# Splitting the first Wq chunk load, and moving the score products ahead of the Wv wait and to the end of the TensorE loop

A Trainium2 kernel in raw Bass, reviewed for correctness before it was run.

## The reference

~~~python
import numpy as np
import jax
import jax.numpy as jnp
def _softmax(x, axis=-1):
    return jax.nn.softmax(x, axis=axis)
def _gelu(x):
    return jax.nn.gelu(x, approximate=True)
def _silu(x):
    return jax.nn.silu(x)
def _sigmoid(x):
    return jax.nn.sigmoid(x)
def _layernorm(x, axis=-1, eps=1e-05):
    m = jnp.mean(x, axis=axis, keepdims=True)
    v = jnp.var(x, axis=axis, keepdims=True)
    return (x - m) / jnp.sqrt(v + eps)
def _scatter_add(tgt, idx, src, axis=0):
    return tgt.at[idx].add(src)
def _segment_sum(src, seg, n):
    return jax.ops.segment_sum(src, seg, n)
kernel_name = 'mk_xattn_seq_d1_seqx_r2_31fe16'
def setup_inputs(seed: int=0):
    np.random.seed(seed)
    _w = jnp.asarray
    def _rec_inputs():
        import jax
        import jax.numpy as jnp
        _rk = jax.random.key(seed)
        x = -0.000125 + 0.9999 * jax.random.normal(jax.random.fold_in(_rk, 1), (16, 256, 512), jnp.float32)
        _lenS = 256 - jax.random.randint(jax.random.fold_in(_rk, 7), (16,), 0, max(1, 256 // 4) + 1, jnp.int32)
        _lenS2 = 256 - jax.random.randint(jax.random.fold_in(_rk, 8), (16,), 0, max(1, 256 // 4) + 1, jnp.int32)
        _ctx_1024P = jax.random.normal(jax.random.fold_in(_rk, 11), (16, 16, 512), jnp.float32)
        _ctx_1024c = jax.random.dirichlet(jax.random.fold_in(_rk, 511), 0.3 * jnp.ones((16,), jnp.float32), (16, 256))
        _ctx_1024t = jnp.einsum('bsk,bkd->bsd', _ctx_1024c, _ctx_1024P)
        _ctx_1024t = _ctx_1024t * jax.lax.rsqrt(jnp.mean(jnp.square(_ctx_1024t)) + 1e-12) * 0.953939
        ctx_1024 = -1.52775e-05 + 0.999936 * (_ctx_1024t + 0.3 * jax.random.normal(jax.random.fold_in(_rk, 611), (16, 256, 512), jnp.float32))
        return (x, ctx_1024)
    x, ctx_1024 = _rec_inputs()
    def _L0_xattn_setup():
        import jax, jax.numpy as jnp
        import numpy as np
        EMB = 512
        key = jax.random.key(seed)
        ks = jax.random.split(key, 8)
        B, Lq, Lk, D = (16, 1024, 1024, EMB)
        scale = 1.0 / np.sqrt(D)
        return {'text_embeds': jax.random.normal(ks[0], (B, Lq, D), jnp.float32), 'step_embeds': jax.random.normal(ks[1], (B, Lk, D), jnp.float32), 'Wq': jax.random.normal(ks[2], (D, D), jnp.float32) * scale, 'bq': jnp.zeros((D,), jnp.float32), 'Wk': jax.random.normal(ks[3], (D, D), jnp.float32) * scale, 'bk': jnp.zeros((D,), jnp.float32), 'Wv': jax.random.normal(ks[4], (D, D), jnp.float32) * scale, 'bv': jnp.zeros((D,), jnp.float32)}
    _L0_xattn_all = _L0_xattn_setup()
    _L0_xattn_in = {k: v for k, v in _L0_xattn_all.items() if k in ('Wq', 'bq', 'Wk', 'bk', 'Wv', 'bv')}
    del _L0_xattn_all
    return {'x': x, 'ctx_1024': ctx_1024, 'L0_xattn_Wq': _L0_xattn_in['Wq'], 'L0_xattn_bq': _L0_xattn_in['bq'], 'L0_xattn_Wk': _L0_xattn_in['Wk'], 'L0_xattn_bk': _L0_xattn_in['bk'], 'L0_xattn_Wv': _L0_xattn_in['Wv'], 'L0_xattn_bv': _L0_xattn_in['bv']}
def reference(x, ctx_1024, L0_xattn_Wq, L0_xattn_bq, L0_xattn_Wk, L0_xattn_bk, L0_xattn_Wv, L0_xattn_bv):
    import jax
    import jax.numpy as jnp
    def _L0_xattn_ref(text_embeds, step_embeds, Wq, bq, Wk, bk, Wv, bv):
        import jax, jax.numpy as jnp
        import numpy as np
        EMB = 512
        Q = jnp.einsum('bqd,de->bqe', text_embeds, Wq) + bq
        K = jnp.einsum('bkd,de->bke', step_embeds, Wk) + bk
        V = jnp.einsum('bkd,de->bke', step_embeds, Wv) + bv
        scores = jnp.einsum('bqe,bke->bqk', Q, K)
        attn = jax.nn.softmax(scores, axis=-1)
        out = jnp.einsum('bqk,bke->bqe', attn, V)
        return out + text_embeds
    x = _L0_xattn_ref(x, ctx_1024, L0_xattn_Wq, L0_xattn_bq, L0_xattn_Wk, L0_xattn_bk, L0_xattn_Wv, L0_xattn_bv)
    return x
_drawn_inputs = setup_inputs
def setup_inputs(seed=0):
    import zlib
    import numpy as np
    out = dict(_drawn_inputs(seed))
    spreads = {'L0_xattn_bq': (0.0, 0.1), 'L0_xattn_bk': (0.0, 0.1), 'L0_xattn_bv': (0.0, 0.1)}
    factors = {}
    for name, (base, spread) in spreads.items():
        noise = np.random.default_rng([zlib.crc32(name.encode()), seed]).standard_normal(out[name].shape)
        drawn = base * np.exp(spread * noise) if base else spread * noise
        out[name] = jnp.asarray(drawn.astype(out[name].dtype))
    for name, factor in factors.items():
        out[name] = (out[name] * factor).astype(out[name].dtype)
    return out
~~~

## The kernel before

This version passed the check below.

~~~python
from contextlib import ExitStack
import concourse.bass as bass
from concourse import mybir
F32 = mybir.dt.float32
F32R = mybir.dt.float32r
ALU = mybir.AluOpType
ACT = mybir.ActivationFunctionType
AX_X = mybir.AxisListType.X
P = 128
PB = 2
def xattn_program(nc, x, xT, cT, WqT, WkT, Wv, bq, bk, bv, out):
    B, L, D = x.shape
    PAIRS = B // PB
    DC = D // P
    LT = L // P
    COLS = PB * L
    TILES = PB * LT
    assert COLS == 512 and D == 512 and DC == TILES == 4 and LT == 2
    with ExitStack() as ctx:
        def sb(name, shape, dt=F32):
            return ctx.enter_context(nc.sbuf_tensor(name, shape, dt))
        def sem(name):
            return ctx.enter_context(nc.semaphore(name))
        wk_raw = sb("wk_raw", [P, DC, D])
        wk_hi, wk_lo = sb("wk_hi", [P, DC, D], F32R), sb("wk_lo", [P, DC, D], F32R)
        wv_hi, wv_lo = sb("wv_hi", [P, DC, D], F32R), sb("wv_lo", [P, DC, D], F32R)
        m_hi, m_lo = sb("m_hi", [P, DC, D], F32R), sb("m_lo", [P, DC, D], F32R)
        x_raw = sb("x_raw", [P, DC, COLS])
        x_hi, x_lo = sb("x_hi", [P, DC, COLS], F32R), sb("x_lo", [P, DC, COLS], F32R)
        c_raw = sb("c_raw", [P, DC, COLS])
        c_hi, c_lo = sb("c_hi", [P, DC, COLS], F32R), sb("c_lo", [P, DC, COLS], F32R)
        t_hi, t_lo = sb("t_hi", [P, DC, COLS], F32R), sb("t_lo", [P, DC, COLS], F32R)
        v_hi, v_lo = sb("v_hi", [P, TILES, D], F32R), sb("v_lo", [P, TILES, D], F32R)
        probs = sb("probs", [P, PB, LT, L])
        pT_hi, pT_lo = sb("pT_hi", [P, PB, LT, L], F32R), sb("pT_lo", [P, PB, LT, L], F32R)
        x_rows = sb("x_rows", [P, TILES, D])
        x_bv = sb("x_bv", [P, TILES, D])
        out_rows = sb("out_rows", [P, TILES, D])
        bv_rows = sb("bv_rows", [P, D])
        u_rows = sb("u_rows", [P, D])
        u_parts = sb("u_parts", [P, D])
        tv_parts = sb("tv_parts", [P, D])
        scaled = sb("scaled", [P, 2, D])
        unused = sb("unused", [P, D])
        bq_col, bk_col = sb("bq_col", [P, DC]), sb("bk_col", [P, DC])
        bqbk = sb("bqbk", [P, DC])
        tbias = sb("tbias", [P, DC])
        r0 = sb("r0", [P, 1])
        r_rows = sb("r_rows", [P, TILES])
        negmax = sb("negmax", [P, TILES])
        exp_bias = sb("exp_bias", [P, TILES])
        rowsum = sb("rowsum", [P, TILES])
        inv_sum = sb("inv_sum", [P, TILES])
        ident = sb("ident", [P, P])
        ones = sb("ones", [P, P])
        wq_raw, wv_raw = x_bv, out_rows
        wq_hi, wq_lo = v_hi, v_lo
        main = [ctx.enter_context(nc.psum_tensor(f"main{k}", [P, 512], F32)) for k in range(4)]
        score = [ctx.enter_context(nc.psum_tensor(f"score{b}", [P, LT, L], F32)) for b in range(PB)]
        probT = [ctx.enter_context(nc.psum_tensor(f"probT{b}", [P, LT, L], F32)) for b in range(PB)]
        m_bank = [score[0], score[1], probT[0], probT[1]]
        wk_loaded = [sem(f"wk_loaded{c}") for c in range(DC)]
        wq_loaded = [sem(f"wq_loaded{c}") for c in range(DC)]
        bqk_loaded, bv_loaded = sem("bqk_loaded"), sem("bv_loaded")
        x_loaded, c_loaded, rows_loaded = sem("x_loaded"), sem("c_loaded"), sem("rows_loaded")
        out_rows_moved = sem("out_rows_moved")
        wk_hi_done, wq_hi_done, wv_hi_done, m_hi_done = sem("wk_hi_done"), sem("wq_hi_done"), sem("wv_hi_done"), sem("m_hi_done")
        wk_lo_done, wq_lo_done, wv_lo_done, m_lo_done = sem("wk_lo_done"), sem("wq_lo_done"), sem("wv_lo_done"), sem("m_lo_done")
        x_hi_done, c_hi_done, t_hi_done, v_hi_done, pT_hi_done = (
            sem("x_hi_done"), sem("c_hi_done"), sem("t_hi_done"), sem("v_hi_done"), sem("pT_hi_done"))
        x_lo_done, c_lo_done, pT_lo_done = sem("x_lo_done"), sem("c_lo_done"), sem("pT_lo_done")
        main_drained = sem("main_drained")
        m_done, t_done, v_done, s_done, pT_done, o_done = (
            sem("m_done"), sem("t_done"), sem("v_done"), sem("s_done"), sem("pT_done"), sem("o_done"))
        tv_parts_done, tv_sums, u_sums, bias_copied = sem("tv_parts_done"), sem("tv_sums"), sem("u_sums"), sem("bias_copied")
        max_done, exp_bias_done, exp_done, inv_done, r_done = (
            sem("max_done"), sem("exp_bias_done"), sem("exp_done"), sem("inv_done"), sem("r_done"))
        ident_zero, consts_done, pool_step, parts_done, x_bv_done = (
            sem("ident_zero"), sem("consts_done"), sem("pool_step"), sem("parts_done"), sem("x_bv_done"))
        def drained_v(j, k):
            return j * 12 + (TILES + k + 1)
        def drained_t_next(j, k):
            return j * 12 + (2 * TILES + k + 1)
        def drained_o(j, k):
            return j * 12 + (3 * TILES + k + 1)
        def steps_of(engine, n):
            return nc.Fori(0, n, engines=[engine.engine], hint_back_edge=True)
        def rows_of(dram, j):
            return dram[bass.ds(j * PB, PB)].rearrange("b (p t) d -> p b (t d)", t=LT)
        def sb_rows(tensor):
            return tensor[:, :, :].rearrange("p (b t) d -> p b (t d)", b=PB)
        block = ctx.enter_context(nc.Block())
        @block.sync
        def _(sp):
            for c in range(DC):
                sp.dma_start(wk_raw[:, c, :], WkT[c]).then_inc(wk_loaded[c], 16)
                sp.dma_start(wq_raw[:, c, :], WqT[c]).then_inc(wq_loaded[c], 16)
                if c == 1:
                    sp.dma_start(bq_col[:, :], bq).then_inc(bqk_loaded, 16)
                    sp.dma_start(bk_col[:, :], bk).then_inc(bqk_loaded, 16)
            sp.dma_start(x_raw[:, :, :], xT[0]).then_inc(x_loaded, 16)
            sp.dma_start(c_raw[:, :, :], cT[0]).then_inc(c_loaded, 16)
            sp.dma_start(wv_raw[:, :, :], Wv.rearrange("(c p) e -> p c e", p=P)).then_inc(out_rows_moved, 16)
            sp.dma_start(sb_rows(x_rows), rows_of(x, 0)).then_inc(rows_loaded, 16)
            sp.dma_start(bv_rows[:, :], bv.to_broadcast([P, D])).then_inc(bv_loaded, 16)
            sp.wait_ge(x_lo_done, DC)
            sp.dma_start(x_raw[:, :, :], xT[1]).then_inc(x_loaded, 16)
            sp.wait_ge(c_lo_done, DC)
            sp.dma_start(c_raw[:, :, :], cT[1]).then_inc(c_loaded, 16)
            sp.wait_ge(x_bv_done, TILES)
            sp.wait_ge(r_done, TILES)
            sp.dma_start(sb_rows(x_rows), rows_of(x, 1)).then_inc(rows_loaded, 16)
            def store(b, j, drained):
                sp.wait_ge(main_drained, drained)
                sp.dma_start(rows_of(out, j)[:, b], sb_rows(out_rows)[:, b]).then_inc(out_rows_moved, 16)
            with steps_of(sp, PAIRS - 2) as j:
                sp.wait_ge(x_lo_done, j * DC + 2 * DC)
                sp.dma_start(x_raw[:, :, :], xT[bass.ds(j + 2, 1)].rearrange("a p c q -> p (a c) q")).then_inc(x_loaded, 16)
                sp.wait_ge(c_lo_done, j * DC + 2 * DC)
                sp.dma_start(c_raw[:, :, :], cT[bass.ds(j + 2, 1)].rearrange("a p c q -> p (a c) q")).then_inc(c_loaded, 16)
                for b in range(PB):
                    store(b, j, drained_o(j, b * LT + LT - 1))
                sp.wait_ge(x_bv_done, j * TILES + 2 * TILES)
                sp.wait_ge(r_done, j * TILES + 2 * TILES)
                sp.dma_start(sb_rows(x_rows), rows_of(x, j + 2)).then_inc(rows_loaded, 16)
            for b in range(PB):
                store(b, PAIRS - 2, drained_o(PAIRS - 2, b * LT + LT - 1))
            for k in range(TILES):
                sp.wait_ge(main_drained, drained_t_next(PAIRS - 1, k))
                b, t = k // LT, k % LT
                sp.dma_start(rows_of(out, PAIRS - 1)[:, b, t * D:(t + 1) * D], out_rows[:, k, :]).then_inc(out_rows_moved, 16)
            sp.wait_ge(out_rows_moved, 16 + 16 * (B - PB) + 16 * TILES)
        @block.gpsimd
        def _(pool):
            pool.memset(ident[:, :], 0.0).then_inc(ident_zero, 1)
            pool.memset(ones[:, :], 1.0).then_inc(consts_done, 1)
            pool.wait_ge(ident_zero, 1)
            pool.affine_select(out=ident[:, :], in_=ident[:, :], compare_op=ALU.not_equal, fill=1.0, base=0,
                               pattern=[[-1, P]], channel_multiplier=1).then_inc(consts_done, 1)
            pool.wait_ge(bqk_loaded, 32)
            steps = [0]
            def step(ins):
                steps[0] += 1
                ins.then_inc(pool_step, 1)
            for c in range(DC):
                pool.wait_ge(wq_loaded[c], 16)
                if c == 0:
                    step(pool.tensor_scalar(u_parts[:, :], wq_raw[:, c, :], bk_col[:, c:c + 1], None, ALU.mult))
                else:
                    step(pool.tensor_scalar(scaled[:, c % 2, :], wq_raw[:, c, :], bk_col[:, c:c + 1], None, ALU.mult))
                    pool.wait_ge(pool_step, steps[0])
                    step(pool.tensor_tensor(u_parts[:, :], u_parts[:, :], scaled[:, c % 2, :], ALU.add))
            pool.wait_ge(pool_step, steps[0])
            pool.tensor_tensor(bqbk[:, :], bq_col[:, :], bk_col[:, :], ALU.mult).then_inc(parts_done, 1)
            def residual(j):
                pool.wait_ge(rows_loaded, j * 16 + 16)
                for t in range(TILES):
                    pool.tensor_tensor(x_bv[:, t, :], x_rows[:, t, :], bv_rows[:, :], ALU.add).then_inc(x_bv_done, 1)
            pool.wait_ge(bv_loaded, 16)
            pool.wait_ge(wq_lo_done, DC)
            residual(0)
            with steps_of(pool, PAIRS - 1) as j:
                pool.wait_ge(main_drained, drained_o(j, TILES - 1))
                residual(j + 1)
        @block.scalar
        def _(act):
            def hi_of(hi, raw, done):
                nc.scalar.copy(hi, raw).then_inc(done, 1)
            for c in range(DC):
                act.wait_ge(wk_loaded[c], 16)
                hi_of(wk_hi[:, c, :], wk_raw[:, c, :], wk_hi_done)
                act.wait_ge(wq_loaded[c], 16)
                hi_of(wq_hi[:, c, :], wq_raw[:, c, :], wq_hi_done)
            act.wait_ge(x_loaded, 16)
            for c in range(DC):
                hi_of(x_hi[:, c, :], x_raw[:, c, :], x_hi_done)
            for k in range(DC):
                act.wait_ge(m_done, k + 1)
                hi_of(m_hi[:, k, :], m_bank[k][:], m_hi_done)
            act.wait_ge(c_loaded, 16)
            for c in range(DC):
                hi_of(c_hi[:, c, :], c_raw[:, c, :], c_hi_done)
            def t_hi_of(k):
                nc.scalar.activation(t_hi[:, k, :], main[k][:, :], ACT.Identity,
                                     bias=tbias[:, k:k + 1]).then_inc(t_hi_done, 1)
            act.wait_ge(out_rows_moved, 16)
            for c in range(DC):
                hi_of(wv_hi[:, c, :], wv_raw[:, c, :], wv_hi_done)
            act.wait_ge(bias_copied, 1)
            for k in range(DC):
                act.wait_ge(t_done, k + 1)
                t_hi_of(k)
            def exponentials(j, b):
                act.wait_ge(exp_bias_done, j * TILES + (b * LT + LT))
                for t in range(LT):
                    n = b * LT + t
                    nc.scalar.activation(probs[:, b, t, :], score[b][:, t, :], ACT.Exp, bias=exp_bias[:, n:n + 1],
                                         accum_out=rowsum[:, n:n + 1]).then_inc(exp_done, 1)
            def values_hi(j, k):
                act.wait_ge(v_done, j * TILES + (k + 1))
                hi_of(v_hi[:, k, :], main[k][:, :], v_hi_done)
            def probs_hi(j, b):
                act.wait_ge(pT_done, j * PB + (b + 1))
                hi_of(pT_hi[:, b, :, :], probT[b][:, :, :], pT_hi_done)
            def softmax_and_values(j):
                exponentials(j, 0)
                exponentials(j, 1)
                values_hi(j, 0)
                values_hi(j, 1)
                probs_hi(j, 0)
                values_hi(j, 2)
                probs_hi(j, 1)
                values_hi(j, 3)
            with steps_of(act, PAIRS - 1) as j:
                act.wait_ge(x_loaded, j * 16 + 32)
                act.wait_ge(t_done, j * DC + DC)
                for c in range(DC):
                    hi_of(x_hi[:, c, :], x_raw[:, c, :], x_hi_done)
                softmax_and_values(j)
                act.wait_ge(c_loaded, j * 16 + 32)
                for k in range(DC):
                    hi_of(c_hi[:, k, :], c_raw[:, k, :], c_hi_done)
                    act.wait_ge(t_done, j * DC + (DC + k + 1))
                    t_hi_of(k)
            softmax_and_values(PAIRS - 1)
        @block.vector
        def _(dve):
            def lo_of(lo, raw, hi, done):
                nc.vector.tensor_tensor(lo, raw, hi.bitcast(F32), ALU.subtract).then_inc(done, 1)
            for c in range(DC):
                dve.wait_ge(wk_hi_done, c + 1)
                lo_of(wk_lo[:, c, :], wk_raw[:, c, :], wk_hi[:, c, :], wk_lo_done)
                dve.wait_ge(wq_hi_done, c + 1)
                lo_of(wq_lo[:, c, :], wq_raw[:, c, :], wq_hi[:, c, :], wq_lo_done)
            for c in range(DC):
                dve.wait_ge(x_hi_done, c + 1)
                lo_of(x_lo[:, c, :], x_raw[:, c, :], x_hi[:, c, :], x_lo_done)
            dve.wait_ge(bqk_loaded, 32)
            nc.vector.tensor_scalar(tv_parts[:, :], wk_raw[:, 0, :], bq_col[:, 0:1], None, ALU.mult).then_inc(tv_parts_done, 1)
            for c in range(1, DC):
                dve.wait_ge(tv_parts_done, c)
                nc.vector.scalar_tensor_tensor(out=tv_parts[:, :], in0=wk_raw[:, c, :], scalar=bq_col[:, c:c + 1],
                                               in1=tv_parts[:, :], op0=ALU.mult, op1=ALU.add).then_inc(tv_parts_done, 1)
            for k in range(DC):
                dve.wait_ge(m_hi_done, k + 1)
                lo_of(m_lo[:, k, :], m_bank[k][:], m_hi[:, k, :], m_lo_done)
            for c in range(DC):
                dve.wait_ge(c_hi_done, c + 1)
                lo_of(c_lo[:, c, :], c_raw[:, c, :], c_hi[:, c, :], c_lo_done)
            dve.wait_ge(tv_sums, 1)
            nc.vector.tensor_copy(tbias[:, :], score[1][:, 0, 0:DC]).then_inc(bias_copied, 1)
            for c in range(DC):
                dve.wait_ge(wv_hi_done, c + 1)
                lo_of(wv_lo[:, c, :], wv_raw[:, c, :], wv_hi[:, c, :], wv_lo_done)
            def t_lo_of(k):
                nc.vector.scalar_tensor_tensor(out=t_lo[:, k, :], in0=main[k][:, :], scalar=tbias[:, k:k + 1],
                                               in1=t_hi[:, k, :].bitcast(F32), op0=ALU.add,
                                               op1=ALU.subtract).then_inc(main_drained, 1)
            def r_of(n, before):
                dve.wait_ge(r_done, before)
                nc.vector.tensor_tensor_reduce(out=unused[:, :], in0=x_rows[:, n, :], in1=u_rows[:, :], scale=1.0,
                                               scalar=r0[:, 0:1], op0=ALU.mult, op1=ALU.add,
                                               accum_out=r_rows[:, n:n + 1]).then_inc(r_done, 1)
            for k in range(DC):
                dve.wait_ge(t_hi_done, k + 1)
                t_lo_of(k)
            dve.wait_ge(u_sums, 1)
            nc.vector.reduce_sum(r0[:, :], probT[0][:, 0, 0:DC], AX_X).then_inc(bias_copied, 1)
            nc.vector.tensor_copy(u_rows[:, :].rearrange("p (a b) -> p a b", a=LT), probT[1][:, :, :]).then_inc(bias_copied, 1)
            dve.wait_ge(rows_loaded, 16)
            dve.wait_ge(bias_copied, 3)
            for n in range(TILES):
                r_of(n, n)
            def maxima(j, b):
                dve.wait_ge(s_done, j * PB + (b + 1))
                nc.vector.tensor_reduce(negmax[:, b * LT:(b + 1) * LT], score[b][:, :, :], AX_X, ALU.max,
                                        negate=True).then_inc(max_done, 1)
                dve.wait_ge(max_done, j * PB + (b + 1))
                dve.wait_ge(r_done, j * TILES + TILES)
                for n in range(b * LT, (b + 1) * LT):
                    nc.vector.tensor_scalar(exp_bias[:, n:n + 1], negmax[:, n:n + 1], r_rows[:, n:n + 1],
                                            r_rows[:, n:n + 1], ALU.subtract, ALU.add).then_inc(exp_bias_done, 1)
            def values_lo(j, k):
                dve.wait_ge(v_hi_done, j * TILES + (k + 1))
                lo_of(v_lo[:, k, :], main[k][:, :], v_hi[:, k, :], main_drained)
            def probs_lo(j, b):
                dve.wait_ge(pT_hi_done, j * PB + (b + 1))
                lo_of(pT_lo[:, b, :, :], probT[b][:, :, :], pT_hi[:, b, :, :], pT_lo_done)
            def next_x_lo(j, c):
                dve.wait_ge(x_hi_done, j * DC + (DC + c + 1))
                lo_of(x_lo[:, c, :], x_raw[:, c, :], x_hi[:, c, :], x_lo_done)
            def inverse_sums(j):
                dve.wait_ge(exp_done, j * TILES + TILES)
                nc.vector.reciprocal(inv_sum[:, :], rowsum[:, :]).then_inc(inv_done, 1)
            def outputs(j):
                dve.wait_ge(inv_done, j + 1)
                dve.wait_ge(x_bv_done, j * TILES + TILES)
                dve.wait_ge(out_rows_moved, j * (16 * PB) + 16)
                for k in range(TILES):
                    dve.wait_ge(o_done, j * TILES + (k + 1))
                    nc.vector.scalar_tensor_tensor(out=out_rows[:, k, :], in0=main[k][:, :], scalar=inv_sum[:, k:k + 1],
                                                   in1=x_bv[:, k, :], op0=ALU.mult,
                                                   op1=ALU.add).then_inc(main_drained, 1)
            with steps_of(dve, PAIRS - 1) as j:
                maxima(j, 0)
                next_x_lo(j, 0)
                maxima(j, 1)
                values_lo(j, 0)
                next_x_lo(j, 1)
                values_lo(j, 1)
                next_x_lo(j, 2)
                probs_lo(j, 0)
                values_lo(j, 2)
                next_x_lo(j, 3)
                probs_lo(j, 1)
                values_lo(j, 3)
                inverse_sums(j)
                dve.wait_ge(rows_loaded, j * 16 + 32)
                for k in range(DC):
                    dve.wait_ge(c_hi_done, j * DC + (DC + k + 1))
                    lo_of(c_lo[:, k, :], c_raw[:, k, :], c_hi[:, k, :], c_lo_done)
                    r_of(k, j * TILES + (TILES + k))
                    dve.wait_ge(t_hi_done, j * DC + (DC + k + 1))
                    t_lo_of(k)
                outputs(j)
            j = PAIRS - 1
            maxima(j, 0)
            maxima(j, 1)
            values_lo(j, 0)
            values_lo(j, 1)
            probs_lo(j, 0)
            values_lo(j, 2)
            probs_lo(j, 1)
            values_lo(j, 3)
            inverse_sums(j)
            outputs(j)
        @block.tensor
        def _(pe):
            def product(dst, a_hi, a_lo, b_hi, b_lo, first, last):
                nc.tensor.matmul(dst, a_hi, b_hi, start=first, stop=False)
                nc.tensor.matmul(dst, a_hi, b_lo, start=False, stop=False)
                return nc.tensor.matmul(dst, a_lo, b_hi, start=False, stop=last)
            def cols(k):
                return slice(k * P, (k + 1) * P)
            for c in range(DC):
                pe.wait_ge(wk_lo_done, c + 1)
                pe.wait_ge(wq_lo_done, c + 1)
                for k in range(DC):
                    mm = product(m_bank[k][:], wq_hi[:, c, cols(k)], wq_lo[:, c, cols(k)],
                                 wk_hi[:, c, :], wk_lo[:, c, :], c == 0, c == DC - 1)
                    if c == DC - 1:
                        mm.then_inc(m_done, 1)
            pe.wait_ge(x_lo_done, DC)
            for c in range(DC):
                pe.wait_ge(m_lo_done, c + 1)
                for k in range(DC):
                    mm = product(main[k][:, :], m_hi[:, c, cols(k)], m_lo[:, c, cols(k)],
                                 x_hi[:, c, :], x_lo[:, c, :], c == 0, c == DC - 1)
                    if c == DC - 1:
                        mm.then_inc(t_done, 1)
                if c == 1:
                    pe.wait_ge(consts_done, 2)
                    pe.wait_ge(tv_parts_done, DC)
                    for k in range(DC):
                        mm = nc.tensor.matmul(score[1][:, 0, k:k + 1], tv_parts[:, cols(k)], ones[:, 0:1],
                                              start=True, stop=True)
                    mm.then_inc(tv_sums, 1)
            pe.wait_ge(parts_done, 1)
            nc.tensor.matmul(probT[0][:, 0, 0:DC], ones[:, :], bqbk[:, :], start=True, stop=True)
            nc.tensor.matmul(probT[1][:], ones[:, :], u_parts[:, :], start=True, stop=True).then_inc(u_sums, 1)
            def scores(j):
                pe.wait_ge(c_lo_done, j * DC + DC)
                for b in range(PB):
                    for t in range(LT):
                        q, kk = b * L + t * P, b * L
                        for c in range(DC):
                            mm = product(score[b][:, t, :], t_hi[:, c, q:q + P], t_lo[:, c, q:q + P],
                                         c_hi[:, c, kk:kk + L], c_lo[:, c, kk:kk + L], c == 0, c == DC - 1)
                    mm.then_inc(s_done, 1)
            def values(j, k):
                pe.wait_ge(main_drained, j * 12 + (k + 1))
                for c in range(DC):
                    mm = product(main[k][:, :], c_hi[:, c, cols(k)], c_lo[:, c, cols(k)],
                                 wv_hi[:, c, :], wv_lo[:, c, :], c == 0, c == DC - 1)
                mm.then_inc(v_done, 1)
            def transposes(j, b):
                pe.wait_ge(exp_done, j * TILES + (b * LT + LT))
                for t in range(LT):
                    for kt in range(LT):
                        mm = nc.tensor.transpose(probT[b][:, kt, cols(t)], probs[:, b, t, cols(kt)], ident[:, :])
                mm.then_inc(pT_done, 1)
            def scores_and_values(j):
                scores(j)
                values(j, 0)
                values(j, 1)
                transposes(j, 0)
                values(j, 2)
                transposes(j, 1)
                values(j, 3)
            def outputs(j, drained_before):
                for b in range(PB):
                    pe.wait_ge(pT_lo_done, j * PB + (b + 1))
                    pe.wait_ge(main_drained, drained_v(j, b * LT + LT - 1))
                    for t in range(LT):
                        k = b * LT + t
                        pe.wait_ge(main_drained, drained_before(j, k))
                        for kt in range(LT):
                            v = b * LT + kt
                            mm = product(main[k][:, :], pT_hi[:, b, kt, cols(t)], pT_lo[:, b, kt, cols(t)],
                                         v_hi[:, v, :], v_lo[:, v, :], kt == 0, kt == LT - 1)
                        mm.then_inc(o_done, 1)
            pe.wait_ge(main_drained, DC)
            pe.wait_ge(bias_copied, 1)
            pe.wait_ge(wv_lo_done, DC)
            with steps_of(pe, PAIRS - 1) as j:
                scores_and_values(j)
                pe.wait_ge(x_lo_done, j * DC + 2 * DC)
                for k in range(DC):
                    pe.wait_ge(main_drained, drained_v(j, k))
                    for c in range(DC):
                        mm = product(main[k][:, :], m_hi[:, c, cols(k)], m_lo[:, c, cols(k)],
                                     x_hi[:, c, :], x_lo[:, c, :], c == 0, c == DC - 1)
                    mm.then_inc(t_done, 1)
                outputs(j, drained_t_next)
            scores_and_values(PAIRS - 1)
            outputs(PAIRS - 1, drained_v)
def kernel(x, ctx_1024, L0_xattn_Wq, L0_xattn_bq, L0_xattn_Wk, L0_xattn_bk, L0_xattn_Wv, L0_xattn_bv):
    import numpy as np
    import concourse.bacc as bacc
    from concourse.bass_utils import run_bass_kernel_spmd
    B, L, D = x.shape
    pairs, chunks, tiles = B // PB, D // P, L // P
    x, c = np.asarray(x), np.asarray(ctx_1024)
    xT = x.reshape(pairs, PB, P, tiles, chunks, P).transpose(0, 5, 4, 1, 3, 2).reshape(pairs, P, chunks, PB * L)
    cT = c.reshape(pairs, PB, L, chunks, P).transpose(0, 4, 3, 1, 2).reshape(pairs, P, chunks, PB * L)
    arrays = {
        "x": x,
        "xT": xT,
        "cT": cT,
        "WqT": np.asarray(L0_xattn_Wq).T.reshape(chunks, P, D),
        "WkT": np.asarray(L0_xattn_Wk).T.reshape(chunks, P, D),
        "Wv": np.asarray(L0_xattn_Wv),
        "bq": np.asarray(L0_xattn_bq).reshape(chunks, P).T,
        "bk": np.asarray(L0_xattn_bk).reshape(chunks, P).T,
        "bv": np.asarray(L0_xattn_bv).reshape(1, D),
    }
    arrays = {f"in_{name}_dram": np.ascontiguousarray(a) for name, a in arrays.items()}
    nc = bacc.Bacc("TRN2", target_bir_lowering=False, num_devices=1)
    args = [nc.dram_tensor(name, a.shape, mybir.dt.from_np(a.dtype), kind="ExternalInput").ap()
            for name, a in arrays.items()]
    out = nc.dram_tensor("out_dram", (B, L, D), F32, kind="ExternalOutput").ap()
    xattn_program(nc, *args, out)
    r = run_bass_kernel_spmd(nc, [arrays], core_ids=[0])
    return r.results[0]["out_dram"]
~~~

## The change

The change shortens start-up. The first 128 columns of Wq chunk 0 arrive in a DMA of their own, so the first weight-fold matmuls can start before the rest of the chunk has been loaded and split into high and low parts. The scores of pair 0 move out of the loop, follow the T chunks as they drain, and no longer stand behind TensorE's own wait for the Wv split. To keep the steady state the same, the TensorE loop is rotated so that each trip ends with the scores of the next pair.

~~~diff
--- before.py
+++ after.py
@@ -59,8 +59,9 @@
         score = [ctx.enter_context(nc.psum_tensor(f"score{b}", [P, LT, L], F32)) for b in range(PB)]
         probT = [ctx.enter_context(nc.psum_tensor(f"probT{b}", [P, LT, L], F32)) for b in range(PB)]
         m_bank = [score[0], score[1], probT[0], probT[1]]
         wk_loaded = [sem(f"wk_loaded{c}") for c in range(DC)]
+        wq_first_loaded = sem("wq_first_loaded")
         wq_loaded = [sem(f"wq_loaded{c}") for c in range(DC)]
         bqk_loaded, bv_loaded = sem("bqk_loaded"), sem("bv_loaded")
         x_loaded, c_loaded, rows_loaded = sem("x_loaded"), sem("c_loaded"), sem("rows_loaded")
         out_rows_moved = sem("out_rows_moved")
@@ -93,9 +94,13 @@
         @block.sync
         def _(sp):
             for c in range(DC):
                 sp.dma_start(wk_raw[:, c, :], WkT[c]).then_inc(wk_loaded[c], 16)
-                sp.dma_start(wq_raw[:, c, :], WqT[c]).then_inc(wq_loaded[c], 16)
+                if c == 0:
+                    sp.dma_start(wq_raw[:, 0, 0:P], WqT[0][:, 0:P]).then_inc(wq_first_loaded, 16)
+                    sp.dma_start(wq_raw[:, 0, P:D], WqT[0][:, P:D]).then_inc(wq_loaded[0], 16)
+                else:
+                    sp.dma_start(wq_raw[:, c, :], WqT[c]).then_inc(wq_loaded[c], 16)
                 if c == 1:
                     sp.dma_start(bq_col[:, :], bq).then_inc(bqk_loaded, 16)
                     sp.dma_start(bk_col[:, :], bk).then_inc(bqk_loaded, 16)
             sp.dma_start(x_raw[:, :, :], xT[0]).then_inc(x_loaded, 16)
@@ -141,8 +146,9 @@
             steps = [0]
             def step(ins):
                 steps[0] += 1
                 ins.then_inc(pool_step, 1)
+            pool.wait_ge(wq_first_loaded, 16)
             for c in range(DC):
                 pool.wait_ge(wq_loaded[c], 16)
                 if c == 0:
                     step(pool.tensor_scalar(u_parts[:, :], wq_raw[:, c, :], bk_col[:, c:c + 1], None, ALU.mult))
@@ -156,9 +162,9 @@
                 pool.wait_ge(rows_loaded, j * 16 + 16)
                 for t in range(TILES):
                     pool.tensor_tensor(x_bv[:, t, :], x_rows[:, t, :], bv_rows[:, :], ALU.add).then_inc(x_bv_done, 1)
             pool.wait_ge(bv_loaded, 16)
-            pool.wait_ge(wq_lo_done, DC)
+            pool.wait_ge(wq_lo_done, DC + 1)
             residual(0)
             with steps_of(pool, PAIRS - 1) as j:
                 pool.wait_ge(main_drained, drained_o(j, TILES - 1))
                 residual(j + 1)
@@ -168,10 +174,14 @@
                 nc.scalar.copy(hi, raw).then_inc(done, 1)
             for c in range(DC):
                 act.wait_ge(wk_loaded[c], 16)
                 hi_of(wk_hi[:, c, :], wk_raw[:, c, :], wk_hi_done)
+                first = P if c == 0 else 0
+                if c == 0:
+                    act.wait_ge(wq_first_loaded, 16)
+                    hi_of(wq_hi[:, 0, 0:P], wq_raw[:, 0, 0:P], wq_hi_done)
                 act.wait_ge(wq_loaded[c], 16)
-                hi_of(wq_hi[:, c, :], wq_raw[:, c, :], wq_hi_done)
+                hi_of(wq_hi[:, c, first:D], wq_raw[:, c, first:D], wq_hi_done)
             act.wait_ge(x_loaded, 16)
             for c in range(DC):
                 hi_of(x_hi[:, c, :], x_raw[:, c, :], x_hi_done)
             for k in range(DC):
@@ -229,10 +239,14 @@
                 nc.vector.tensor_tensor(lo, raw, hi.bitcast(F32), ALU.subtract).then_inc(done, 1)
             for c in range(DC):
                 dve.wait_ge(wk_hi_done, c + 1)
                 lo_of(wk_lo[:, c, :], wk_raw[:, c, :], wk_hi[:, c, :], wk_lo_done)
-                dve.wait_ge(wq_hi_done, c + 1)
-                lo_of(wq_lo[:, c, :], wq_raw[:, c, :], wq_hi[:, c, :], wq_lo_done)
+                first = P if c == 0 else 0
+                if c == 0:
+                    dve.wait_ge(wq_hi_done, 1)
+                    lo_of(wq_lo[:, 0, 0:P], wq_raw[:, 0, 0:P], wq_hi[:, 0, 0:P], wq_lo_done)
+                dve.wait_ge(wq_hi_done, c + 2)
+                lo_of(wq_lo[:, c, first:D], wq_raw[:, c, first:D], wq_hi[:, c, first:D], wq_lo_done)
             for c in range(DC):
                 dve.wait_ge(x_hi_done, c + 1)
                 lo_of(x_lo[:, c, :], x_raw[:, c, :], x_hi[:, c, :], x_lo_done)
             dve.wait_ge(bqk_loaded, 32)
@@ -343,10 +357,13 @@
             def cols(k):
                 return slice(k * P, (k + 1) * P)
             for c in range(DC):
                 pe.wait_ge(wk_lo_done, c + 1)
-                pe.wait_ge(wq_lo_done, c + 1)
                 for k in range(DC):
+                    if c == 0 and k < 2:
+                        pe.wait_ge(wq_lo_done, k + 1)
+                    elif k == 0:
+                        pe.wait_ge(wq_lo_done, c + 2)
                     mm = product(m_bank[k][:], wq_hi[:, c, cols(k)], wq_lo[:, c, cols(k)],
                                  wk_hi[:, c, :], wk_lo[:, c, :], c == 0, c == DC - 1)
                     if c == DC - 1:
                         mm.then_inc(m_done, 1)
@@ -367,14 +384,16 @@
                     mm.then_inc(tv_sums, 1)
             pe.wait_ge(parts_done, 1)
             nc.tensor.matmul(probT[0][:, 0, 0:DC], ones[:, :], bqbk[:, :], start=True, stop=True)
             nc.tensor.matmul(probT[1][:], ones[:, :], u_parts[:, :], start=True, stop=True).then_inc(u_sums, 1)
-            def scores(j):
+            def scores(j, first=False):
                 pe.wait_ge(c_lo_done, j * DC + DC)
                 for b in range(PB):
                     for t in range(LT):
                         q, kk = b * L + t * P, b * L
                         for c in range(DC):
+                            if first and (b, t) == (0, 0):
+                                pe.wait_ge(main_drained, c + 1)
                             mm = product(score[b][:, t, :], t_hi[:, c, q:q + P], t_lo[:, c, q:q + P],
                                          c_hi[:, c, kk:kk + L], c_lo[:, c, kk:kk + L], c == 0, c == DC - 1)
                     mm.then_inc(s_done, 1)
             def values(j, k):
@@ -388,10 +407,9 @@
                 for t in range(LT):
                     for kt in range(LT):
                         mm = nc.tensor.transpose(probT[b][:, kt, cols(t)], probs[:, b, t, cols(kt)], ident[:, :])
                 mm.then_inc(pT_done, 1)
-            def scores_and_values(j):
-                scores(j)
+            def values_and_transposes(j):
                 values(j, 0)
                 values(j, 1)
                 transposes(j, 0)
                 values(j, 2)
@@ -408,22 +426,23 @@
                             v = b * LT + kt
                             mm = product(main[k][:, :], pT_hi[:, b, kt, cols(t)], pT_lo[:, b, kt, cols(t)],
                                          v_hi[:, v, :], v_lo[:, v, :], kt == 0, kt == LT - 1)
                         mm.then_inc(o_done, 1)
-            pe.wait_ge(main_drained, DC)
             pe.wait_ge(bias_copied, 1)
+            scores(0, first=True)
             pe.wait_ge(wv_lo_done, DC)
             with steps_of(pe, PAIRS - 1) as j:
-                scores_and_values(j)
+                values_and_transposes(j)
                 pe.wait_ge(x_lo_done, j * DC + 2 * DC)
                 for k in range(DC):
                     pe.wait_ge(main_drained, drained_v(j, k))
                     for c in range(DC):
                         mm = product(main[k][:, :], m_hi[:, c, cols(k)], m_lo[:, c, cols(k)],
                                      x_hi[:, c, :], x_lo[:, c, :], c == 0, c == DC - 1)
                     mm.then_inc(t_done, 1)
                 outputs(j, drained_t_next)
-            scores_and_values(PAIRS - 1)
+                scores(j + 1)
+            values_and_transposes(PAIRS - 1)
             outputs(PAIRS - 1, drained_v)
 def kernel(x, ctx_1024, L0_xattn_Wq, L0_xattn_bq, L0_xattn_Wk, L0_xattn_bk, L0_xattn_Wv, L0_xattn_bv):
     import numpy as np
     import concourse.bacc as bacc
~~~

## The check

The check is the build for the chip, then a run in the instruction-level simulator with its race detector on. The run must end, and the outputs must be finite and agree with the reference within bounds. The ways it can end:

A. it passes
B. a data race: two accesses to the same memory (SBUF, PSUM or DRAM) that nothing orders, a PSUM bank conflict among them
C. a semaphore race: a wait that different increments can meet, or an increment or clear that is not ordered with a wait and can change what the wait sees
D. deadlock or hang: instructions wait on each other for ever, whether the build finds the cycle, the simulator stops, or the run times out
E. NaN or inf turns up in an output or on the way
F. wrong values: finite, but they differ from the reference by more than the check allows
G. a read of memory that was never written or still holds another tile's data, or an access out of bounds
H. the build refuses the kernel: no space, an operand or instruction that the hardware rules do not allow, or a check of the builder such as low-precision accumulation
I. the chip stops the program with an error

## The review, before the run

**wq_hi_done and wq_lo_done counts.** Chunk 0 now increments each semaphore twice and chunks 1 to 3 once each, so both end at 5.
- VectorE waits `wq_hi_done, 1` for columns 0:128. It then waits `c + 2`, which is 2, 3, 4, 5.
- TensorE at `c == 0` waits 1 for k=0, and `cols(0)` is 0:128. It waits 2 for k=1, which covers columns 128:512 and so k=2 and k=3.
- For c=1..3 the `elif k == 0` branch waits 3, 4, 5. Since `wk_lo_done, c + 1` is kept, no count is off by one.
- Each semaphore has a single incrementing engine, ScalarE or VectorE, working in program order.

**wq_raw, which is also x_bv.** Two DMAs write disjoint columns on separate semaphores.
- ScalarE waits for `wq_first_loaded` before the first slice and `wq_loaded[0]` before the rest.
- VectorE inherits both through `wq_hi_done`.
- GpSimd reads the whole of chunk 0 and waits for both semaphores.
- The overwrite in `residual(0)` is guarded by `pool.wait_ge(wq_lo_done, DC + 1)`. It therefore waits for the fifth subtract, which follows every ScalarE read. GpSimd's own reads are closed by `pool_step`.

**wq_hi and wq_lo, which are also v_hi and v_lo.** They are overwritten only after `v_done`, which TensorE raises long after the M products. TensorE may read columns 0:128 while ScalarE or VectorE writes 128:512, but the bytes do not overlap.

**First scores.** This is the place that deserves the least trust, because the blanket `pe.wait_ge(main_drained, DC)` has gone.
- The group for (b,t)=(0,0) waits `main_drained, c + 1` before chunk c.
- VectorE's first four `main_drained` increments are exactly `t_lo_of(0..3)`, and each follows `t_hi_done, k + 1`. Both T parts of chunk c are therefore ready.
- After c=3 the count is 4, so the later (b,t) groups need no further wait.
- `c_lo_done, DC` covers c_hi and c_lo.
- score[0] was last read as m_bank[0], closed by `m_lo_done`. score[1] was last read by the tbias copy, closed by `bias_copied, 1`, which still precedes the scores.
- ScalarE and VectorE may be reading main[k] meanwhile, but score and main occupy different banks.

**Wv.** `pe.wait_ge(wv_lo_done, DC)` still precedes the first `values(0, 0)`, TensorE's first reader of wv_hi and wv_lo.

**Rotated loop.** Unrolled, the TensorE order is scores(0), then [values(j), T(j+1), outputs(j), scores(j+1)] for j=0..6, then values(7) and outputs(7). The work order matches the old one.
- scores(j+1) waits `(j+1)*4+4`. At j=6 this is 32, and VectorE produces 4 + 7*4 = 32.
- t_lo of the next pair is complete because `outputs(j, drained_t_next)` has already waited up to j*12+12.
- score[b] reuse is ordered: `transposes(j, b)` waited on `exp_done`, which follows the maxima and the exponentials.
- s_done totals 2 + 7*2 = 16, which meets the last wait of 7*2+2.
- An expression in `j + 1` inside a loop was already used by `residual(j + 1)`.

**Deadlock at start-up.** The scores of pair 0 need t_lo. That needs t_hi, which needs bias_copied 1, hence tv_sums, which TensorE issues earlier. VectorE waits for `u_sums` after t_lo, and TensorE issues that before scores(0). VectorE then waits for `s_done`, which needs only work already released. No cycle appears.

**probT reuse.** `transposes(0, b)` waits on `exp_done`. That follows `exp_bias_done`, which VectorE raises after reading r0 and u_rows out of probT.

**Shapes, dtypes and build.** The slices are [128,128] and [128,384] on both sides, fp32 with aligned starts. The bitcast keeps the element size. One more semaphore leaves the total near 52 of the 256 on the core, of which some are reserved.

**Numerics.** The operands and the accumulation order within each group are unchanged. A pause inside the open score[0] group is harmless, because nothing else touches that bank.

No suspicion remains open. The residual risk is a missed ordering in the first score group or in the split chunk.

A 93%, B 2.5%, C 1%, D 1%, E 0.3%, F 0.8%, G 0.4%, H 0.8%, I 0.2%.

Forecast: A

## The result

The version passed the check.

## Which parts matter

Each of these was run through the same check:

- the change without its part at lines 145 to 160 (from `for c in range(DC):`) of the kernel before: failed with a data race ("RaceCondition: Single-core race (core 0) / WRITE(x_bv) without proper synchronization with prior op READ(x_bv) which is DVE instruction #9, but this WRITE is only synchronized with DVE instructions through #7. / Prior Instruction I-357 : DVE TensorTensor wait:S[wq_hi_done]>=5 out=[dt.float32r@v_lo_set+1536:[[2048, 128], [1, 512]]] in=[dt.float32@x_bv_set+1536:[[2048, 128], [1, 512]], dt.float32@v_hi_set+1536:[[2048, 128], [1, 512]]] op=AluOpType.subtract  update:S[wq_lo_done]++1")
- the change without its part at lines 172 to 234 (from `act.wait_ge(wq_loaded[c], 16)`) of the kernel before: deadlocked ("DeadlockException: Deadlock detected! / simulate(): machine quiescent with 53 timeline(s) still parked — deadlock: /   core 0 I-167: parked on SemWait { wait: SyncWait { sync_type: semaphore, id: 120, ant_name: Some("wq_lo_done"), wait_mode: sem_ge_imm, wait_value: Some(5), wait_reg: None }, receive_overhead_ns: 8 }")

## Why

The change raises the number of increments on two semaphores and moves work past waits. Both runs with a part left out bear on the first half.

**The x_bv overwrite.** `wq_raw` is `x_bv`, so `residual(0)` on GpSimd overwrites bytes that VectorE reads for the low parts of Wq. The order comes from `pool.wait_ge(wq_lo_done, DC + 1)`. VectorE now runs, in order, wk0, wq0 columns 0:128, wq0 columns 128:512, wk1, wq1, wk2, wq2, wk3, wq3. Counted from one, wq2 is the seventh instruction and raises `wq_lo_done` to 4. Wq3 is the ninth and raises it to 5.

The run without the part at lines 145 to 160 put the threshold back to `DC`. It reported a write of x_bv against a read by DVE instruction #9, "only synchronized with DVE instructions through #7". The reported read sits at offset 1536 = 3 × 512, which is chunk 3. The unchanged-looking 4 still named a valid count, but an earlier instruction.

That run also dropped `pool.wait_ge(wq_first_loaded, 16)`. The reported race is not about that line, so what its absence alone would do was not run.

**The number of increments.** The waits for 5 can be met only because ScalarE and VectorE each raise their semaphore twice for chunk 0. The run without the part at lines 172 to 234 restored one increment per chunk, so `wq_lo_done` ends at 4.

In code order, VectorE's four Wq subtracts stand in its first loop, before the x split and `dve.wait_ge(m_hi_done, k + 1)`. TensorE's `pe.wait_ge(wq_lo_done, c + 2)` at c=3 stands in its first loop, before any `m_done`. GpSimd's wait for 5 stands before `residual(0)`.

VectorE's fourth increment of `wq_lo_done` is thus its last. No later instruction supplies the fifth that both waiters ask for. By the code, ScalarE then waits for `m_done` and VectorE for `m_hi_done`. The message shows one wait on `wq_lo_done` for 5, and does not name its engine.

**TensorE's early start.** With c=0, k=0 reads columns 0:128 after count 1, and k=1 waits for 2, which covers columns 128:512 for k=1 to 3. A wait for 1 at k=1 would leave those reads unordered against the second subtract (not run).

**The first scores.** The blanket `pe.wait_ge(main_drained, DC)` became `pe.wait_ge(main_drained, c + 1)` in the first group. VectorE's first four increments of `main_drained` are `t_lo_of(0)` to `t_lo_of(3)`, each after its `t_hi_done`. After c=3 all four T chunks are ready for the other groups. Dropping the wait would leave t_lo unordered (not run).

**The rotated loop.** `scores(j + 1)` at j=6 waits for `c_lo_done` 32. VectorE supplies 4 + 7 × 4 = 32. `outputs(j, drained_t_next)` has already waited for `main_drained` up to j*12+12, the last t_lo of the next pair. Score banks are free because `transposes(j, b)` waited for `exp_done`. Leaving `scores(j)` at the head as well would compute scores twice per trip (not run).

The passing run covers the score moves as a whole. No run removes them or their waits singly, and nothing shown measures the time saved.

## On a chip

A simulator pass does not show the start-up saving on a chip, nor chip timing of PSUM accesses, where the Trainium skill's page "PSUM — Partial Sum Buffer" says overlapping accesses by two engines to one bank and quadrant raise an error. The split load itself does not lean on DMA order: each half has its own semaphore and its readers wait for the full 16, VectorE through `wq_hi_done`, which is what the Trainium skill's page "DMA: Bandwidth & Descriptors" asks for. The rest is read from the code; no chip run is shown.

## The review in hindsight

The forecast was right. The step that decided it was counting each consumer of `wq_hi_done` and `wq_lo_done` again after chunk 0 began to increment twice, and including GpSimd: "It therefore waits for the fifth subtract, which follows every ScalarE read." The two runs with a part left out confirm both sides of that count. Threshold 4 leaves the chunk 3 subtract unordered, and four increments leave a wait for 5 unmet.

The review named the first score group as the least trusted place. No run tests that group alone, so its ranking is neither confirmed nor refuted. Its argument there holds by the code: VectorE's first four `main_drained` increments are the four t_lo chunks.

## What to carry to other kernels

When one step is split so that it increments a semaphore twice, recount every wait on that semaphore on every engine, including those that guard the reuse of an aliased buffer. A threshold left too low still passes its wait and can leave a race; a threshold above the last count that the semaphore reaches is never met and deadlocks. Name the exact instruction that each wait value stands for, before and after the split.
